# A change to a kernel

A Trainium2 kernel in raw Bass. Each change is traced through the code before it is run; then its result is given, and at the end why.

## The inputs

From the reference program:

~~~python
kernel_name = 'mk_seq_preln_d1_jaxref_r8_34a9e8'
~~~

The reference program's inputs, by name, type and shape:

~~~text
L0_attn_x: float32 [4, 1024, 128]
L0_attn_ln1_g: float32 [128]
L0_attn_ln1_b: float32 [128]
L0_attn_ln2_g: float32 [128]
L0_attn_ln2_b: float32 [128]
L0_attn_Wqkv: float32 [128, 384]
L0_attn_Wo: float32 [128, 128]
L0_attn_W1: float32 [128, 512]
L0_attn_b1: float32 [512]
L0_attn_W2: float32 [512, 128]
L0_attn_b2: float32 [128]
L0_ffn_Wq: float32 [128, 128]
L0_ffn_bq: float32 [128]
L0_ffn_Wk: float32 [128, 128]
L0_ffn_bk: float32 [128]
L0_ffn_Wv: float32 [128, 128]
L0_ffn_bv: float32 [128]
L0_ffn_Wo: float32 [128, 128]
L0_ffn_bo: float32 [128]
L0_ffn_Wg: float32 [128, 8]
L0_ffn_bg: float32 [8]
L0_ffn_W1: float32 [8, 128, 512]
L0_ffn_b1: float32 [8, 512]
L0_ffn_W2: float32 [8, 512, 128]
L0_ffn_b2: float32 [8, 128]
L0_ffn_g1: float32 [128]
L0_ffn_be1: float32 [128]
L0_ffn_g2: float32 [128]
L0_ffn_be2: float32 [128]
~~~

## The kernel

This version passes the check below. Parts that the changes do not touch are left out, as marked.

~~~python
from contextlib import ExitStack
import numpy as np
import concourse.bass as bass
from concourse import mybir
F32 = mybir.dt.float32
BF16 = mybir.dt.bfloat16
U32 = mybir.dt.uint32
I32 = mybir.dt.int32
ALU = mybir.AluOpType
ACT = mybir.ActivationFunctionType
AX = mybir.AxisListType
P = 128
B, S, D = 4, 1024, 128
H, DH = 16, 8
E, FF = 8, 512
# ... lines 16 to 18 left out
NQT = S // P
G = 512
GT = G // P
HALVES = S // G
GROUPS = B * HALVES
T = B * S
EPS = 1e-5
SCALE = float(DH) ** -0.5
LOW = -3.0e38
TOPK = 2
TILES = S // P
JOINED = 2
SECTIONS = B // JOINED
ST = JOINED * TILES
SIDES = 2
BLOCKS = TOPK * ST // SIDES + E - 1
SLOTS = BLOCKS * SIDES * P
ROW = 2 * FF + FC + D
W_BUFS = 4
X_RUN, X_BUFS = 2 * SIDES, 3
# ... lines 39 to 44 stand in the diff
KS = NS * DH
MAX_ROWS = 3
STORED = (0, 1, 2, 0)
Q_RUNS = ((0, 0, 2), (2, 0, 4))
K_RUNS = ((0, 0, 4), (4, 0, 2))
ROW_LOADS = 2 * (len(Q_RUNS) + len(K_RUNS))
M0, M1 = KS, KS + MAX_ROWS
HALF = P // 2
PAIRS = HG // 2
PARTS = PAIRS
NRING = 9
RING = 2 * NRING
QB = 3
# ... lines 58 to 105 left out
def build(nc, t, out):
    with ExitStack() as ctx:
        def sb(name, shape, dt=F32):
            return ctx.enter_context(nc.sbuf_tensor(name, shape, dt))
        def sem(name):
            return ctx.enter_context(nc.semaphore(name))
        dram = {}
        for n in (1, 2):
            dram[f"qk{n}"] = nc.dram_tensor(f"qk_parts{n}", [len(STORED), 2, NG, 2, DH, 2 * S], BF16, kind="Internal").ap()
            dram[f"o{n}"] = nc.dram_tensor(f"heads_out{n}", [NG, P, S], F32, kind="Internal").ap()
            dram[f"rcp{n}"] = nc.dram_tensor(f"reciprocals{n}", [B, H, S], F32, kind="Internal").ap()
        expert_d = nc.dram_tensor("expert_rows", [E, P, ROW], F32, kind="Internal").ap()
        xs_d = [nc.dram_tensor(f"sorted_in{i}", [SLOTS, D], F32, kind="Internal").ap() for i in range(SECTIONS)]
        pair_d = [nc.dram_tensor(f"pair_out{i}", [1 + PAIRED + SLOTS, D], F32, kind="Internal").ap() for i in range(SECTIONS)]
# ... lines 120 to 124 left out
        def tokens(dram_ap, b, half):
            return dram_ap[bass.ds(b * S + half * G, G), :].rearrange("(t p) d -> p t d", p=P)
# ... lines 127 to 131 left out
        rope = {n: sb(f"rope{n}", [P, 2, S]) for n in (1, 2)}
# ... lines 133 to 149 left out
        e_base = sb("e_base", [P, ST])
# ... lines 151 to 154 left out
        ones_b = sb("ones_b", [P, P], BF16)
# ... lines 156 to 160 left out
        unused_row = sb("unused_row", [P, PLACES])
        row_of = sb("row_of", [P, TOPK * ST], U32)
        place_of = sb("place_of", [P, TOPK * ST], U32)
        row_b = sb("row_b", [P, TOPK * ST], BF16)
        place_b = sb("place_b", [P, TOPK * ST], BF16)
        upper = sb("upper", [P, PLACES])
        pair_f = sb("pair_f", [P, PLACES])
        pairs = sb("pairs", [P, SECTIONS, PLACES], U32)
# ... lines 169 to 183 left out
        xsT = rope[2][:, 1, S - 2 * SIDES * P:S].rearrange("p (a s) -> p a s", a=2)
        xm = sb("xm", [P, GT, D])[:, :, :]
        gate = sb("gate", [P, ST, E])
        top = sb("top", [P, ST, 8])
        top_i = sb("top_i", [P, ST, 8], U32)
        top_f = sb("top_f", [P, TOPK, ST])
        gap = sb("gap", [P, ST])
        e2 = sb("e2", [P, ST])
        esum = sb("esum", [P, ST])
        pw = sb("pw", [P, SECTIONS, TOPK, ST])
        chosen = sb("chosen", [P, TOPK, ST, E])
        picked = sb("picked", [P, ST + 1, E], BF16)
# ... lines 196 to 200 left out
        slot_te = sb("slot_te", [P, ST, E])
        slot_pick = sb("slot_pick", [P, TOPK, ST, E])
        slots_f = sb("slots_f", [P, TOPK, ST])
        block_f = sb("block_f", [P, BLOCKS])
        slots = sb("slots", [P, SECTIONS, TOPK, ST], U32)
        passed = sb("passed", [P, BLOCKS, E - 1])
        block_expert = sb("block_expert", [P, SECTIONS, BLOCKS], I32)
        k_work = sb("k_work", [P, QB, 2 * S], BF16)
        k_rows = [k_work[:, i, :].rearrange("p (l s) -> p l s", l=2) for i in range(QB)]
        q_work = sb("q_work", [P, QB, 2 * S], BF16)
        q_rows = [q_work[:, i, :].rearrange("p (l s) -> p l s", l=2) for i in range(QB)]
        xz = sb("xz", [P, GT, D])[:, :, :]
        xa = sb("xa", [P, GT, D])[:, :, :]
        v_ones = [sb(f"v_ones{i}", [P, NQT, HG, 32]) for i in range(QB)]
# ... lines 215 to 236 left out
        max_T = sb("max_T", [HG * 3, S], BF16)
# ... lines 238 to 243 left out
        loaded = sem("loaded")
        loaded_late = sem("loaded_late")
        set_up = sem("set_up")
        loaded_rope = sem("loaded_rope")
        loaded_masks = sem("loaded_masks")
        ones_set = sem("ones_set")
        rcp_s = {x: sem(f"reciprocals_{x}") for x in ("in", "rcp", "out")}
        rows_made = sem("rows_made")
        zeroed = sem("zeroed")
        T_BANK, V_BANK, QK_BANK, QK_BANKS, WO_BANK = 3, 2, 4, 3, 7
        names = ("zT", "hT", "qk", "v", "v_kept", "products", "rot", "high", "rest", "middle", "low")
        project_s = {x: sem(f"project_{x}") for x in names}
        project_stored = [sem(f"project_stored{i}") for i in range(MAX_ROWS)]
        class Project:
# ... lines 258 to 317 left out
            def keep(self, act, n):
# ... lines 319 to 321 left out
                to = v_all[:, b * S:(b + 1) * S].rearrange("p (h k c) -> p k h c", h=H // HG, k=NQT)
                act.activation(to[:, half * GT:(half + 1) * GT, :, :],
                               bank[V_BANK].rearrange("p (k h c) -> p k h c", k=GT, h=H // HG),
                               ACT.Copy).then_inc(s["v_kept"], 1)
            def input(self, act, n):
# ... lines 327 to 333 left out
                else:
                    act.activation(hT[:, :], bank[T_BANK], ACT.Copy).then_inc(s["hT"], 1)
            def high(self, act, n):
# ... lines 337 to 340 left out
                act.activation(parts[:, 0, :, :], rot[:, :, :], ACT.Copy).then_inc(s["high"], 1)
            def middle(self, act, n):
# ... lines 343 to 347 left out
                act.activation(parts[:, 1, :, :], rest[:, :, :], ACT.Copy).then_inc(s["middle"], 1)
# ... lines 349 to 357 left out
        class Attention:
            def __init__(self, a):
# ... lines 360 to 377 left out
                self.s = {x: sem(f"attend{a}_{x}") for x in names}
                self.rows_in = [sem(f"attend{a}_rows_in{i}") for i in range(QB)]
                self.out = [sem(f"attend{a}_out{i}") for i in range(HALVES)]
            def buf_of(self, what, g, c):
                return chunk_buf[self.slot_of[what, g, c] % CHUNK_BUFS]
            def load(self, sp, i):
                buf = i % QB
                for part in range(MAX_ROWS):
                    sp.wait_ge(proj[self.a].stored[part], 16 * STORED.count(part) * (proj[self.a].base + HALVES * (i // HG + 1)))
                for i_qk, (tile, runs) in enumerate(((q_work, Q_RUNS), (k_work, K_RUNS))):
                    for par in range(2):
                        for slot, first, count in runs:
                            r = par * HALF + slot * DH
# ... lines 391 to 409 left out
            def sp_maxima(self, sp, i):
                sp.wait_ge(self.s["max_out"], i + 1)
                for j in range(HG):
                    pair, par = divmod(j, 2)
                    sp.dma_start(q_rows[i % QB][par * HALF + M0:par * HALF + M1, pair, :],
                                 max_T[MAX_ROWS * j:MAX_ROWS * j + MAX_ROWS, :]).then_inc(self.s["max_in"], 16)
            def sp(self, sp, between=None, before=None):
                self.sp_maxima(sp, 0)
                for i in range(NG - 1):
# ... lines 419 to 421 left out
                    if i + QB < NG:
                        sp.wait_ge(self.s["scores"], (i + 1) * self.ne)
                        self.load(sp, i + QB)
# ... lines 425 to 430 left out
            def pe(self, pe, front=None, between=None):
# ... lines 432 to 448 left out
                def chunk(g, c):
                    qt, pair, kh, width, masked = self.chunks[c]
                    q, k, to = q_rows[g % QB], k_rows[g % QB], self.buf_of("chunk", g, c)
                    if c == 0:
                        pe.wait_ge(self.rows_in[g % QB], 16 * ROW_LOADS * (g // QB + 1))
                    free(self.slot_of["chunk", g, c])
                    for par in range(2):
                        r = par * HALF
                        last = pe.matmul(to[:, par, 0:width], q[r:r + M0, pair, qt * P:(qt + 1) * P],
                                         k[r:r + M0, pair, kh * G:kh * G + width], start=True, stop=not masked)
                    if masked:
                        for half in range(2):
                            for par in range(2):
                                r, c0 = par * HALF, half * HALF
                                last = pe.matmul(to[:, par, width - P + c0:width], half_ident[r:r + HALF, half, :],
                                                 later_keys[r:r + HALF, half, c0:P], start=False, stop=half == 1)
# ... lines 465 to 473 left out
                def unit(i, u):
                    qh, kt, c0, masked, *_ = self.steps[u // PAIRS]
                    pair = u % PAIRS
                    q, k = q_rows[i % QB], k_rows[i % QB]
# ... lines 478 to 481 left out
                    for par in range(2):
                        r, e = par * HALF, first + par
# ... lines 484 to 489 left out
                    if masked:
                        for half in range(2):
                            for par in range(2):
                                r, c1 = par * HALF, (half + 1) * HALF
                                last = pe.matmul(to[par][:, 0:c1], half_ident[r:r + HALF, half, :],
                                                 later_keys_T[r:r + HALF, half, 0:c1], start=False, stop=half == 1)
                                if half:
                                    last.then_inc(s["scores"], 1)
                def values(i, v):
# ... lines 499 to 507 left out
                    for j in range(HG):
                        last = pe.matmul(bank[7][32 * j:32 * j + 32, c0 + part * w:c0 + (part + 1) * w],
                                         v_ones[i % QB][:, kt, j, :],
# ... lines 511 to 570 left out
            def act(self, act, between=None):
                s = self.s
                def maxima(g):
# ... lines 574 to 576 left out
                    act.activation(max_T[:, :], self.buf_of("transposes", g, 0)[:, 0, :].bitcast(BF16)[0:MAX_ROWS * HG, :],
                                   ACT.Copy).then_inc(s["max_out"], 1)
# ... lines 579 to 586 left out
                def values(i, v):
# ... lines 588 to 594 left out
                    act.activation(o_sums[:, qh, :], bank[7], ACT.Copy).then_inc(s["sums"], 1)
# ... lines 596 to 605 left out
            def pool(self, pool, between=None):
                s = self.s
                def v_in(g):
                    if g >= QB:
                        pool.wait_ge(s["values"], (g - QB + 1) * self.nv)
                    pool.wait_ge(proj[self.a].s["v_kept"], proj[self.a].base + HALVES * (g // HG + 1))
                    src = v_all[:, bass.ts(g, NQT * HG * DH)].rearrange("p (k j d) -> p k j d", k=NQT, j=HG)
                    pool.tensor_copy(v_ones[g % QB][:, :, :, 0:DH], src).then_inc(s["v_in"], 1)
# ... lines 614 to 631 left out
        first = {x: sem(f"first_{x}") for x in ("moments", "offset", "z", "ln")}
        x_here = [sem(f"first_x_here{i}") for i in range(3)]
        ln_out = [sem(f"first_ln_out{i}") for i in range(2)]
        mid = {x: sem(f"mid_{x}") for x in ("heads", "product", "xc", "moments_x", "offset_x", "xd",
                                            "T", "yT", "up", "gelu", "down", "with_b2", "xcx", "xf",
                                            "moments_z", "offset_z", "z", "zo", "xm", "x_out", "z_out", "fold", "folded")}
        heads_here = [sem(f"mid_heads_here{i}") for i in range(2)]
        rows_here = [sem(f"mid_rows_here{i}") for i in range(2)]
        FRONT = ("heads", "product", "xc", "moments", "offset", "xd", "T", "x1T", "x1",
                 "logits")
        end = {x: sem(f"end_{x}") for x in FRONT}
        end.update({x: sem(f"end_{x}") for x in ("gate", "gap", "e2", "picked", "ranks", "sort", "slots", "blocks", "marks", "inverse", "pairs", "counted",
                                                 "xs_T", "xsT", "up", "gelu", "down", "y",
                                                 "sum", "link", "tail_moments",
                                                 "tail_offset", "normal", "scaled", "weighted")})
        end_heads = [sem(f"end_heads_here{i}") for i in range(HALVES)]
        finished = [sem(f"end_finished{i}") for i in range(SETS)]
        end_out = [sem(f"end_stored{i}") for i in range(SETS)]
        w_here = [sem(f"end_w_here{i}") for i in range(W_BUFS)]
        xs_here = [sem(f"end_xs_here{i}") for i in range(X_BUFS)]
        scattered = [sem(f"end_scattered{i}") for i in range(2)]
        pairs_out = [sem(f"end_pairs_out{i}") for i in range(SECTIONS)]
        picked_up = [sem(f"end_picked_up{i}") for i in range(SETS)]
        LOAD_FROM = GROUPS - QB
        def transposes(pe, to, src):
            for g in range(GT):
                last = pe.transpose(to[:, g * P:(g + 1) * P], src[:, g, :], ident[:, :])
            return last
        def tile_of(i):
            return prob_slots[:, i, :].rearrange("p (t d) -> p t d", t=GT)
        f_x, f_ln, f_z = [tile_of(i) for i in range(3)], [tile_of(i) for i in (3, 4)], [tile_of(i) for i in (5, 6)]
        m_heads, m_rcp = [heads_in[:, i, :] for i in (0, 1)], [heads_in[:, i, :] for i in (2, 3)]
        m_ln, m_x = (heads_tok[:, :, :], xa), [front[:, i, :].rearrange("p (t d) -> p t d", t=GT) for i in (2, 3)]
        m_hidden, m_xf = prob_slots[:, 0:FC, :], tile_of(6)
        m_xd, m_xc = [front[:, i, :].rearrange("p (t d) -> p t d", t=GT) for i in (0, 1)]
        m_zo = tile_of(17)
        m_xcx = [o_sums[:, i, :].rearrange("p (t d) -> p t d", t=GT) for i in range(2)]
        e_heads, e_rcp = m_heads, m_rcp
        e_z = (heads_tok[:, :, :], xa)
# ... lines 671 to 674 left out
        y_picked = prob_slots[:, 0:TOPK * SETS, :].rearrange("p (k i) (t d) -> p k i t d", k=SETS, t=GT)
# ... lines 676 to 678 left out
        N_PAIRS = TOPK * ST
        spots = [tile[:, 0:N_PAIRS * P].rearrange("p (n r) -> p n r", r=P) for tile in (first_spots, prob_halves)]
        marks = [tile[:, 0:2 * N_PAIRS * PLACES].rearrange("p (n a c) -> p n a c", a=2, c=PLACES)
                 for tile in (first_marks, prob_halves[:, 4 * 2 * G:])]
        places = [tile[:, 0:N_PAIRS * PLACES].rearrange("p (n c) -> p n c", c=PLACES)
                  for tile in (k_work[:, 1, :], prob_halves[:, 8 * 2 * G:])]
        y_rows = [x[:, i, :].bitcast(F32) for x in (k_work, q_work) for i in range(QB)]
        y_kept = [x[:, i * SIDES * D:(i + 1) * SIDES * D] for x in y_rows for i in range(4)]
        y_late = [x[:, :, :, :].rearrange("p a b c -> p (a b c)")[:, i * SIDES * D:(i + 1) * SIDES * D]
                  for x in v_ones for i in range(4)]
        def y_of(m):
            section, j = divmod(m, BLOCKS)
            return (y_kept if section == 0 else y_late + y_kept)[j].rearrange("p (b d) -> p b d", b=SIDES)
# ... lines 692 to 699 left out
        def hidden(m, f):
            return bank[2 * (m % 2) + f // 2][:, f % 2 * SIDES * P:(f % 2 + 1) * SIDES * P]
# ... lines 702 to 721 left out
        for r in (0, HALF):
            for tile, x in ((half_ident, "ident_b"), (later_keys, "later_keys"), (later_keys_T, "later_keys_T")):
                masks.append((tile[r:r + HALF, :, :], t[x].rearrange("(h p) k -> p h k", h=2)))
# ... lines 725 to 727 left out
        late.append((b2_rows[:, 0, :], t["b2"].rearrange("(o d) -> o d", o=1).broadcast_to([P, D])))
        late.append((bo_rows[:, 0, :], t["bo"].rearrange("(o d) -> o d", o=1).broadcast_to([P, D])))
        late.append((bg_rows[:, 0, :], t["bg"].rearrange("(o e) -> o e", o=1).broadcast_to([P, E])))
# ... lines 731 to 733 left out
        for i, x in enumerate(("g1", "be1", "g2", "be2")):
            late.append((ln_rows[:, i, :], t[x].rearrange("(o d) -> o d", o=1).broadcast_to([P, D])))
# ... lines 736 to 738 left out
        for e in range(E):
# ... lines 740 to 743 left out
            made.append((expert_d[e, :, 2 * FF + FC:ROW], t["eb2"][e:e + 1, :].broadcast_to([P, D])))
        LATE_RUN, MADE_RUN = -(-len(late) // (NG - 2)), -(-len(made) // (NG - 2))
        def ready(eng):
            eng.wait_ge(loaded, 16 * len(early))
            eng.wait_ge(set_up, 1)
        def all_ready(eng):
            eng.wait_ge(loaded_masks, 16 * len(masks))
            eng.wait_ge(loaded_late, 16 * len(late))
        @block.sync
        def _(sp):
            def load_first(n):
                if n >= 3:
                    sp.wait_ge(first["ln"], n - 2)
                sp.dma_start(f_x[n % 3], tokens(x_in, *divmod(n, HALVES))).then_inc(x_here[n % 3], 16)
            load_first(0)
            for to, src in early:
                sp.dma_start(to, src).then_inc(loaded, 16)
            load_first(1)
            load_first(2)
            sp.dma_start(rope[1][:, :, :], t["rope1"]).then_inc(loaded_rope, 16)
            for n in range(GROUPS):
                sp.wait_ge(first["ln"], n + 1)
                sp.dma_start(tokens(x_ln_d, *divmod(n, HALVES)), f_ln[n % 2]).then_inc(ln_out[n % 2], 16)
                if n + 3 < GROUPS:
                    load_first(n + 3)
# ... lines 769 to 775 stand in the diff
                if n == 1:
                    for to, src in masks:
                        sp.dma_start(to, src).then_inc(loaded_masks, 16)
            def load_late(i):
                for to, src in late[LATE_RUN * i:LATE_RUN * (i + 1)]:
                    sp.dma_start(to, src).then_inc(loaded_late, 16)
                for to, src in made[MADE_RUN * i:MADE_RUN * (i + 1)]:
                    sp.dma_start(to, src).then_inc(rows_made, 16)
                if i == 0:
                    sp.wait_ge(set_up, 1)
                if i < B:
                    section, side = divmod(i, SIDES)
                    to = xs_d[section].rearrange("(k p) d -> p k d", p=P)[:, side * BLOCKS:(side + 1) * BLOCKS, :]
                    sp.dma_start(to, zeros[:, :, :].broadcast_to([P, BLOCKS, D])).then_inc(zeroed, 16)
            attend[1].sp(sp, between=load_late)
            def load_heads(n):
# ... lines 792 to 798 left out
                src = dram["rcp1"][b, :, half * G:(half + 1) * G].rearrange("h (o s) -> h o s", o=1).broadcast_to([H, DH, G])
# ... lines 800 to 835 left out
            def load_front(q, k):
# ... lines 837 to 848 left out
                src = dram["rcp2"][q, :, k * G:(k + 1) * G].rearrange("h (o s) -> h o s", o=1).broadcast_to([H, DH, G])
# ... lines 850 to 859 left out
                n = HALVES * q + k
                sp.wait_ge(finished[n % SETS], n // SETS + 1)
                sp.dma_start(tokens(x_out, q, k), e_xm[n % SETS]).then_inc(end_out[n % SETS], 16)
            def load_expert(m):
                section, j = divmod(m, BLOCKS)
                sp.wait_ge(end["blocks"], section + 1)
                if m >= W_BUFS:
                    sp.wait_ge(end["y"], m - W_BUFS + 1)
                which = sp.value_load(block_expert[0:1, section, j:j + 1], min_val=0, max_val=E - 1)
                sp.dma_start(expert[:, m % W_BUFS, :], expert_d[bass.ds(which, 1), :, :].rearrange("o p r -> (o p) r")
                             ).then_inc(w_here[m % W_BUFS], 16)
            def load_rows(section, i):
                u = X_LOADS * section + i
                count = min(X_RUN, BLOCKS * SIDES - X_RUN * i)
                if i == 0:
                    sp.wait_ge(scattered[section], 16 * TOPK * ST)
                if u >= X_BUFS:
                    before, r = divmod(u - X_BUFS, X_LOADS)
                    sp.wait_ge(end["xs_T"], BLOCKS * before + min(X_RUN // SIDES * (r + 1), BLOCKS))
                src = xs_d[section][X_RUN * i * P:(X_RUN * i + count) * P, :].rearrange("(k p) d -> p k d", p=P)
                sp.dma_start(xs_in[:, u % X_BUFS, 0:count, :], src).then_inc(xs_here[u % X_BUFS], 16)
            def load_pairs(q, k):
                n = HALVES * q + k
                section, batch = divmod(q, JOINED)
                sp.wait_ge(pairs_out[section], 16 * PLACES)
                if n >= SETS:
                    sp.wait_ge(end["sum"], GT * (n - SETS + 1))
                at = batch * TILES + k * GT
                rows = pair_d[section][1:1 + PAIRED, :].rearrange("(i t p) d -> i p t d", i=TOPK, p=P)
                for i in range(TOPK):
                    sp.dma_start(y_picked[:, n % SETS, i, :, :], rows[i, :, at:at + GT, :]).then_inc(picked_up[n % SETS], 16)
            def load_ahead(i):
                for q in range(FIRST):
                    if i == FRONT_GROUP[q] - 1:
                        for k in range(HALVES):
                            load_front(q, k)
                if i == NG - 2:
                    sp.wait_ge(mid["x_out"], 16 * GROUPS)
                    sp.wait_ge(rows_made, 16 * len(made))
                    for m in range(W_BUFS - 1):
# ... lines 900 to 907 left out
            for section in range(SECTIONS):
                for j in range(BLOCKS):
                    m = BLOCKS * section + j
                    if j == BLOCKS - 1 and section + 1 < SECTIONS:
                        for i in range(2):
                            load_rows(section + 1, i)
                    if m + W_BUFS - 1 < SECTIONS * BLOCKS:
# ... lines 915 to 926 left out
                load_pairs(*divmod(HALVES * (B - JOINED) + h, HALVES))
                load_x(*divmod(HALVES * (B - JOINED) + h, HALVES))
            for h in range(SETS):
                store_out(*divmod(HALVES * (B - JOINED) + h, HALVES))
            for h in range(SETS):
                sp.wait_ge(end_out[h], 16 * SECTIONS)
        @block.gpsimd
        def _(pool):
            pool.memset(e_base[:, :], float(np.exp(1.0)))
            pool.memset(zeros[:, :, :], 0.0)
            pool.memset(ones_b[:, :], 1.0)
            pool.memset(picked[:, ST, :], 0.0)
# ... lines 939 to 944 stand in the diff
                if n >= 2:
                    pool.wait_ge(first["ln"], n - 1)
                pool.tensor_tensor(first_rstd[:, k, :, :], first_var[:, k, :, :], minus_halves[:, :, :],
                                   ALU.pow).then_inc(first["offset"], 1)
                pool.wait_ge(first["offset"], 2 * n + 1)
                pool.tensor_tensor(first_offset[:, k, :, :], first_rstd[:, k, :, :],
                                   first_mean[:, k:k + 1, :].broadcast_to([P, 2, GT]), ALU.mult).then_inc(first["offset"], 1)
            first_root(0)
            first_root(1)
            for i in range(QB):
                pool.memset(v_ones[i][:, :, :, :], 1.0)
            for n in range(GROUPS):
# ... lines 957 to 961 left out
            def add_b2(n):
                pool.wait_ge(rows_here[n % 2], 32 * (n // 2 + 1))
                pool.tensor_tensor(m_x[n % 2], m_x[n % 2], b2_rows[:, :, :].broadcast_to([P, GT, D]),
# ... lines 965 to 977 left out
            def add_bo(n):
# ... lines 979 to 982 left out
                pool.tensor_tensor(m_zo, xz, bo_rows[:, :, :].broadcast_to([P, GT, D]), ALU.add).then_inc(mid["zo"], 1)
            def add_be2(n):
# ... lines 985 to 987 left out
                pool.tensor_tensor(xm, m_xf, ln_rows[:, 3:4, :].broadcast_to([P, GT, D]), ALU.add).then_inc(mid["xm"], 1)
# ... lines 989 to 1014 left out
            def first_x1(q, k):
                n = HALVES * q + k
                pool.wait_ge(end["xd"], n + 1)
                to = x1s[:, q, k * GT:(k + 1) * GT, :]
                pool.tensor_tensor(to, e_xd[k], ln_rows[:, 0:1, :].broadcast_to([P, GT, D]), ALU.mult).then_inc(end["scaled"], 1)
                pool.wait_ge(end["scaled"], n + 1)
                pool.tensor_tensor(to, to, ln_rows[:, 1:2, :].broadcast_to([P, GT, D]), ALU.add).then_inc(end["x1"], 1)
            def end_root(q, k):
                n = HALVES * q + k
                pool.wait_ge(end["moments"], 4 * n + 4)
                if q:
                    pool.wait_ge(end["xd"], n - 1)
                pool.tensor_tensor(rstd[:, k, :], ve[:, k, :], minus_half[:, :], ALU.pow).then_inc(end["offset"], 1)
                pool.wait_ge(end["offset"], 2 * n + 1)
                pool.tensor_tensor(offset[:, k, :], rstd[:, k, :], minus_mean[:, k, :], ALU.mult).then_inc(end["offset"], 1)
            def shares(section):
                pool.wait_ge(end["gap"], section + 1)
                pool.tensor_tensor(e2[:, :], e_base[:, :], gap[:, :], ALU.pow).then_inc(end["e2"], 1)
            def scatter(section, first, last):
                if first == 0:
                    pool.wait_ge(end["slots"], section + 1)
                    if section == 0:
                        pool.wait_ge(zeroed, 16 * B)
                for tile in range(first, last):
# ... lines 1039 to 1044 stand in the diff
            def give_out(m):
                section, j = divmod(m, BLOCKS)
                if j == 0:
                    pool.wait_ge(end["pairs"], section + 1)
# ... lines 1049 to 1054 stand in the diff
                n = HALVES * q + k
                pool.wait_ge(end["tail_moments"], 4 * n + 4)
                if q:
                    pool.wait_ge(end["normal"], n - 1)
                pool.tensor_tensor(tail_rstd[:, k, :], tail_ve[:, k, :], minus_half[:, :], ALU.pow).then_inc(end["tail_offset"], 1)
                pool.wait_ge(end["tail_offset"], 2 * n + 1)
                pool.tensor_tensor(tail_offset[:, k, :], tail_rstd[:, k, :], tail_mean[:, k, :],
                                   ALU.mult).then_inc(end["tail_offset"], 1)
            def fronts(i, point):
                for q in range(FIRST):
                    for k in range(HALVES):
                        if (i, point) == ((FRONT_GROUP[q], 0) if q < JOINED else (NG - 2, 1)):
                            first_scale(q, k)
                for q in range(FIRST):
                    for k in range(HALVES):
                        if (i, point) == (FRONT_GROUP[q], 0):
                            end_root(q, k)
                        if q < JOINED and (i, point) == (FRONT_GROUP[q], 1):
                            first_x1(q, k)
                if (i, point) == (SORT_GROUP, 0):
                    shares(0)
                for part in range(4):
                    if (i, point) == (SORT_GROUP + part // 2, 1 + part % 2):
                        scatter(0, part * ST // 4, (part + 1) * ST // 4)
            attend[2].pool(pool, fronts)
            for j in range(2):
                give_out(j)
            for k in range(HALVES):
                end_root(B - 1, k)
            for j in range(2, 6):
                give_out(j)
            shares(1)
            scatter(1, 0, ST)
            for j in range(6, BLOCKS):
                give_out(j)
            for j in range(BLOCKS):
                for h in range(HALVES * JOINED):
                    if j == ROOT_AT[h]:
                        tail_root(*divmod(h, HALVES))
                give_out(BLOCKS + j)
            def tail_finish(n):
                h = n % SETS
                pool.wait_ge(end["normal"], n + 1)
                pool.wait_ge(picked_up[h], 48 * (n // SETS + 1))
                pool.tensor_tensor(e_sum[h], e_sum[h], ln_rows[:, 2:3, :].broadcast_to([P, GT, D]), ALU.mult).then_inc(end["weighted"], 1)
                pool.wait_ge(end["weighted"], h + 1)
                pool.tensor_tensor(e_xm[h], e_sum[h], e_xm[h], ALU.add).then_inc(finished[h], 1)
            for h in range(SETS):
                tail_root(*divmod(SETS + h, HALVES))
# ... lines 1104 to 1106 left out
        def _(pe):
# ... lines 1108 to 1142 left out
            def first_x(i, u):
                if (i, u) == (NG - 1, FOLD_UNIT):
                    all_ready(pe)
                    pe.wait_ge(attend[1].s["chunk_max"], NG * attend[1].nc)
                    pe.matmul(bank[V_BANK][:, 0:P], bv_col[:, :].broadcast_to([P, P]), w_o[2][:, :], start=True,
                              stop=True).then_inc(mid["fold"], 1)
                    pe.wait_ge(end["counted"], 1)
                    pe.matmul(bank[V_BANK][:, P:2 * P], ones_b[:, :], before_b[:, :], start=True, stop=True).then_inc(mid["fold"], 1)
# ... lines 1151 to 1199 left out
            def ranks(section):
# ... lines 1201 to 1203 left out
                pe.matmul(to[:, 0:(ST + 1) * E], before_b[:, :], picked[:, :, :].rearrange("p t e -> p (t e)"),
                          start=True, stop=False)
                for i in range(ST):
                    last = pe.matmul(to[:, (i + 1) * E:(ST + 1) * E], ones_b[:, :],
                                     picked[:, i:i + 1, :].broadcast_to([P, ST - i, E]), start=False, stop=i == ST - 1)
                last.then_inc(end["ranks"], 1)
            def invert(section):
# ... lines 1211 to 1213 left out
                n = TOPK * ST
                for i in range(n):
                    last = pe.matmul(inverse_bank(section)[:, 0:2 * PLACES], spots[section][:, i, :], marks[section][:, i, :, :].rearrange("p a c -> p (a c)"),
                                     start=i == 0, stop=i == n - 1)
                last.then_inc(end["inverse"], 1)
            def turn_rows(m):
                section, j = divmod(m, BLOCKS)
                i, at = divmod(SIDES * j, X_RUN)
# ... lines 1222 to 1225 left out
                for side in range(SIDES):
                    last = pe.transpose(bank[X_BANK][:, side * P:(side + 1) * P], xs_in[:, u % X_BUFS, at + side, :], ident[:, :])
# ... lines 1228 to 1239 left out
            def down(m):
# ... lines 1241 to 1243 left out
                for side in range(SIDES):
                    for f in range(FC):
                        last = pe.matmul(bank[Y_BANK][:, side * P:(side + 1) * P], h_block[:, m % 2, f, side * P:(side + 1) * P],
# ... lines 1247 to 1261 left out
            for section in range(SECTIONS):
                for j in range(BLOCKS):
                    m = BLOCKS * section + j
                    up(m)
                    if m + 1 < SECTIONS * BLOCKS:
# ... lines 1267 to 1269 left out
                    if section + 1 < SECTIONS:
# ... lines 1271 to 1281 left out
            down(SECTIONS * BLOCKS - 1)
        @block.vector
        def _(dve):
            def first_moments(n):
                k = n % 2
                dve.wait_ge(x_here[n % 3], 16 * (n // 3 + 1))
                for g in range(GT):
                    last = dve.bn_stats(stats[:, k, g, :], f_x[n % 3][:, g, :])
                last.then_inc(first["moments"], 1)
                dve.wait_ge(first["moments"], 5 * n + 1)
                for g in range(GT):
                    last = dve.bn_aggr(mv[:, k, g, :], stats[:, k, g, :])
                last.then_inc(first["moments"], 1)
                dve.wait_ge(first["moments"], 5 * n + 2)
                if n >= 2:
                    dve.wait_ge(first["offset"], 2 * n - 2)
                mean, var = mv[:, k, :, 0], mv[:, k, :, 1]
# ... lines 1299 to 1306 stand in the diff
            for n in range(GROUPS):
                proj[1].rope(dve, n, n % HALVES)
                proj[1].rotate(dve, n)
                if n + 2 < GROUPS:
                    first_moments(n + 2)
                proj[1].residual(dve, n)
            attend[1].dve(dve)
            all_ready(dve)
            def scale_heads(n):
                dve.wait_ge(heads_here[n % 2], 32 * (n // 2 + 1))
                if n:
                    dve.wait_ge(mid["product"], n)
                dve.tensor_tensor(headsT[:, :], m_heads[n % 2], m_rcp[n % 2], ALU.mult).then_inc(mid["heads"], 1)
# ... lines 1320 to 1360 left out
            dve.tensor_scalar(unused_row[:, :], iota_b[:, 0:PLACES], float(P), row_id[:, :], ALU.mult, ALU.add).then_inc(end["counted"], 1)
# ... lines 1362 to 1378 left out
            dve.tensor_scalar(full_blocks[:, :], iota_e[:, :], float(SIDES * P), None, ALU.mult)
            this = iota_e[:, :].rearrange("p (e o) -> p e o", o=1).broadcast_to([P, E, E])
            other = iota_e[:, :].rearrange("p (o e) -> p o e", o=1).broadcast_to([P, E, E])
# ... lines 1382 to 1389 left out
            def end_moments(n, k, src, at, kept, sems):
# ... lines 1391 to 1436 left out
            def rows_of(i):
                return ln_rows[:, i:i + 1, :].broadcast_to([P, GT, D])
            def end_gate(q, k):
                n = HALVES * q + k
                dve.wait_ge(end["logits"], n + 1)
                at = q % JOINED * TILES + k * GT
                dve.tensor_tensor(gate[:, at:at + GT, :],
                                  front_bank("logits", q, k)[:, 0:GT * E].rearrange("p (t e) -> p t e", e=E),
                                  bg_rows[:, :, :].broadcast_to([P, GT, E]), ALU.add).then_inc(end["gate"], 1)
# ... lines 1446 to 1460 left out
            def choose(section):
# ... lines 1462 to 1464 left out
                link(dve.tensor_copy(top_f[:, :, :], top_i[:, :, 0:TOPK].rearrange("p t i -> p i t")))
                experts = iota_e[:, :].rearrange("p (o e) -> p o e", o=1).broadcast_to([P, ST, E])
                for i in range(TOPK):
                    last = dve.tensor_tensor(chosen[:, i, :, :], experts,
                                             top_f[:, i, :].rearrange("p (t o) -> p t o", o=1).broadcast_to([P, ST, E]),
# ... lines 1470 to 1473 left out
                dve.tensor_tensor(picked[:, 0:ST, :], chosen[:, 0, :, :], chosen[:, 1, :, :], ALU.add).then_inc(end["picked"], 1)
# ... lines 1475 to 1480 left out
            def sort(section):
# ... lines 1482 to 1488 left out
                within = rank_bank(section)[:, 0:ST * E].rearrange("p (t e) -> p t e", e=E)
                total = rank_bank(section)[:, ST * E:(ST + 1) * E].rearrange("p (e o) -> p e o", o=1)
                step(dve.tensor_tensor(compared[:, :, :], total.broadcast_to([P, E, TILES]),
                                       full_blocks[:, :].rearrange("p (o t) -> p o t", o=1).broadcast_to([P, E, TILES]), ALU.is_gt))
                step(dve.tensor_reduce(blocks_of[:, 0, :], compared[:, :, :], AX.X, ALU.add))
                step(dve.tensor_tensor(earlier[:, :, :], blocks_of[:, :, :].broadcast_to([P, E, E]), before_e[:, :, :], ALU.mult))
                step(dve.tensor_reduce(start_of[:, 0, :], earlier[:, :, :], AX.X, ALU.add))
                step(dve.scalar_tensor_tensor(slot_te[:, :, :], start_of[:, :, :].broadcast_to([P, ST, E]), float(SIDES * P), within,
                                              ALU.mult, ALU.add))
                for i in range(TOPK):
# ... lines 1499 to 1502 left out
                step(dve.tensor_tensor(end_of[:, :, :], start_of[:, :, :], blocks_of[:, :, :], ALU.add))
                ids = block_ids[:, :, :].rearrange("p a e -> p (a e)")[:, 0:BLOCKS].rearrange("p (j o) -> p j o", o=1)
                step(dve.tensor_tensor(passed[:, :, :], ids.broadcast_to([P, BLOCKS, E - 1]),
                                       end_of[:, :, 0:E - 1].broadcast_to([P, BLOCKS, E - 1]), ALU.is_ge))
                step(dve.tensor_reduce(block_f[:, :], passed[:, :, :], AX.X, ALU.add))
                dve.tensor_copy(block_expert[:, section, :], block_f[:, :]).then_inc(end["blocks"], 1)
            def keep_rows(m):
                dve.wait_ge(end["xs_T"], m + 1)
                if m >= 2:
                    dve.wait_ge(end["up"], m - 1)
                dve.tensor_copy(xsT[:, m % 2, :], bank[X_BANK][:, 0:SIDES * P]).then_inc(end["xsT"], 1)
            def keep_y(m):
                section, j = divmod(m, BLOCKS)
                dve.wait_ge(end["down"], m + 1)
                if section and j == KEPT:
                    dve.wait_ge(pairs_out[0], 16 * PLACES)
                bias = expert[:, m % W_BUFS, 2 * FF + FC:ROW].rearrange("p (o d) -> p o d", o=1).broadcast_to([P, SIDES, D])
                dve.tensor_tensor(y_of(m), bank[Y_BANK][:, 0:SIDES * D].rearrange("p (b d) -> p b d", b=SIDES), bias,
                                  ALU.add).then_inc(end["y"], 1)
            def spot_ids(section):
                if section:
                    dve.wait_ge(end["inverse"], section)
                pair_slots = slots[:, section, :, :].rearrange("p i t -> p (i t)")
                dve.wait_ge(end["slots"], section + 1)
                dve.tensor_scalar(row_of[:, :], pair_slots, P - 1, None, ALU.bitwise_and)
                link(dve.tensor_scalar(place_of[:, :], pair_slots, 7, None, ALU.logical_shift_right))
                dve.tensor_copy(row_b[:, :], row_of[:, :])
                link(dve.tensor_copy(place_b[:, :], place_of[:, :]))
            def make_spots(section, i):
                n = N_PAIRS // 2
                rows = row_b[:, i * n:(i + 1) * n].rearrange("p (n o) -> p n o", o=1).broadcast_to([P, n, P])
                ids = iota_b[:, :].rearrange("p (o r) -> p o r", o=1).broadcast_to([P, n, P])
                dve.tensor_tensor(spots[section][:, i * n:(i + 1) * n, :], rows, ids, ALU.is_equal)
            def make_places(section):
                n = N_PAIRS
                at = place_b[:, :].rearrange("p (n o) -> p n o", o=1).broadcast_to([P, n, PLACES])
                ids = iota_b[:, 0:PLACES].rearrange("p (o c) -> p o c", o=1).broadcast_to([P, n, PLACES])
                link(dve.tensor_tensor(places[section], at, ids, ALU.is_equal))
                dve.tensor_scalar(marks[section][:, :, 0, :], places[section], row_id[:, :], None, ALU.mult)
            def make_marks(section):
                n = N_PAIRS
                groups = iota_b[:, 0:n].rearrange("p (n o) -> p n o", o=1).broadcast_to([P, n, PLACES])
                dve.tensor_tensor(marks[section][:, :, 1, :], places[section], groups, ALU.mult).then_inc(end["marks"], 1)
            def make_pairs(section):
                dve.wait_ge(end["inverse"], section + 1)
                link(dve.tensor_scalar(upper[:, :], inverse_bank(section)[:, PLACES:2 * PLACES], float(P), None, ALU.mult))
                dve.scalar_tensor_tensor(pair_f[:, :], inverse_bank(section)[:, 0:PLACES], 0.0, unused_row[:, :], ALU.is_equal, ALU.mult)
                link(dve.tensor_tensor(upper[:, :], inverse_bank(section)[:, 0:PLACES], upper[:, :], ALU.add))
                link(dve.tensor_tensor(pair_f[:, :], pair_f[:, :], upper[:, :], ALU.add))
                dve.tensor_copy(pairs[:, section, :], pair_f[:, :]).then_inc(end["pairs"], 1)
            def combine(q, k):
# ... lines 1554 to 1561 left out
                for g in range(GT):
                    tile = k * GT + g
                    at = batch * TILES + tile
                    last = dve.scalar_tensor_tensor(e_sum[h][:, g, :], y_picked[:, h, 0, g, :], pw[:, section, 0, at:at + 1],
                                                    x1s[:, q, tile, :], ALU.mult, ALU.add)
                link(last)
                for g in range(GT):
                    at = batch * TILES + k * GT + g
                    dve.scalar_tensor_tensor(e_sum[h][:, g, :], y_picked[:, h, 1, g, :], pw[:, section, 1, at:at + 1],
# ... lines 1571 to 1619 left out
            for section in range(SECTIONS + 1):
                for j in range(BLOCKS):
                    m = BLOCKS * section + j
                    if section < SECTIONS:
# ... lines 1624 to 1626 left out
                        if m + 1 < SECTIONS * BLOCKS:
# ... lines 1628 to 1630 left out
                    if section + 1 < SECTIONS:
# ... lines 1632 to 1645 left out
                    if 0 < m <= SECTIONS * BLOCKS:
                        keep_y(m - 1)
                    if section + 1 < SECTIONS:
# ... lines 1649 to 1671 left out
                    if section:
                        for h in range(SETS):
# ... lines 1674 to 1676 left out
                            if j == FINISH_AT[h] and (section < SECTIONS or h == SETS - 1):
                                finish(q, k)
        @block.scalar
        def _(act):
            def first_z(n):
                k = n % 2
                act.wait_ge(first["offset"], 2 * n + 2)
                if n >= 2:
                    act.wait_ge(proj[1].s["zT"], n - 1)
                for g in range(GT):
                    last = act.activation(f_z[k][:, g, :], f_x[n % 3][:, g, :], ACT.Identity,
                                          scale=first_rstd[:, k, 0, g:g + 1], bias=first_offset[:, k, 0, g:g + 1])
                last.then_inc(first["z"], 1)
            def first_ln(n):
                k = n % 2
                if n >= 2:
                    act.wait_ge(ln_out[k], 16 * (n // 2))
                for g in range(GT):
# ... lines 1695 to 1700 stand in the diff
            first_z(1)
            first_ln(0)
            first_ln(1)
            for n in range(GROUPS):
                proj[1].keep(act, n)
                if n + 1 < GROUPS:
                    proj[1].input(act, n + 1)
                proj[1].high(act, n)
                proj[1].middle(act, n)
                if n + 2 < GROUPS:
                    first_z(n + 2)
                    first_ln(n + 2)
# ... lines 1713 to 1809 left out
            for section in range(SECTIONS + 1):
                for j in range(BLOCKS):
                    if section < SECTIONS:
                        gelu(BLOCKS * section + j)
                    if section + 1 < SECTIONS:
# ... lines 1815 to 1823 left out
def _rope_tables(half_split):
    inv = (np.float32(10000.0) ** (-(np.arange(0, DH, 2, dtype=np.float32) / np.float32(DH)))).astype(np.float32)
    theta = np.arange(S, dtype=np.float32)[:, None] * inv[None, :]
    table = np.zeros((P, 2, S), np.float32)
# ... lines 1828 to 1841 left out
def kernel(**inputs):
# ... lines 1843 to 1877 left out
    out = nc.dram_tensor("out_x", (B, S, D), F32, kind="ExternalOutput").ap()
    build(nc, t, out)
    return run_bass_kernel_spmd(nc, [arrays], core_ids=[0]).results[0]["out_x"]
~~~

## The check

Each version is built for the chip and then run in the instruction-level simulator with its race detector on. The run must end, and the outputs must be finite and agree with the reference within bounds. A version can fail by a data race, a semaphore race, a deadlock, NaN or inf, wrong values, a read of memory that it has not written, or a refusal by the build. The simulator fills memory that was never written with NaN and refuses most reads of bytes that still belong to an earlier tile.

## Change 1, to the kernel above

~~~diff
--- before.py
+++ after.py
@@ -39,6 +39,7 @@
 PAIRED = TOPK * ST * P
 PLACES = BLOCKS * SIDES
 KEPT = 12
+ON_WAY = 4
 SETS = HALVES * JOINED
 X_LOADS = -(-BLOCKS * SIDES // X_RUN)
 NS = 6
@@ -769,7 +770,7 @@
                 proj[1].store(sp, n, 0)
                 if n >= LOAD_FROM:
                     if n == LOAD_FROM:
-                        sp.wait_ge(ones_set, 2)
+                        sp.wait_ge(ones_set, 2 * QB)
                     attend[1].load(sp, n - LOAD_FROM)
                 proj[1].store(sp, n, 1)
                 proj[1].store(sp, n, 2)
@@ -939,6 +940,9 @@
             pool.memset(minus_halves[:, :, :], -0.5)
             pool.memset(minus_half[:, :], -0.5).then_inc(set_up, 1)
             pool.wait_ge(set_up, 1)
+            for i in range(QB):
+                pool.memset(k_work[HALF + 32:P, i, :], 1.0).then_inc(ones_set, 1)
+            pool.wait_ge(ones_set, 2 * QB)
             def first_root(n):
                 k = n % 2
                 pool.wait_ge(first["moments"], 5 * n + 5)
@@ -1039,6 +1043,8 @@
                     if tile % GT == 0:
                         pool.wait_ge(end["x1"], HALVES * JOINED * section + tile // GT + 1)
                     for i in range(TOPK):
+                        if TOPK * tile + i >= ON_WAY:
+                            pool.wait_ge(scattered[section], 16 * (TOPK * tile + i - ON_WAY + 1))
                         pool.indirect_dma_start(xs_d[section], bass.IndirectOffsetOnAxis(slots[:, section, i, tile:tile + 1], 0),
                                                 x1s[:, JOINED * section + tile // TILES, tile % TILES, :], None
                                                 ).then_inc(scattered[section], 16)
@@ -1049,6 +1055,8 @@
                 pool.wait_ge(end["y"], m + 1)
                 for side in range(SIDES):
                     at = SIDES * j + side
+                    if at >= ON_WAY:
+                        pool.wait_ge(pairs_out[section], 16 * (at - ON_WAY + 1))
                     pool.indirect_dma_start(pair_d[section], bass.IndirectOffsetOnAxis(pairs[:, section, at:at + 1], 0),
                                             y_of(m)[:, side, :], None).then_inc(pairs_out[section], 16)
             def tail_root(q, k):
@@ -1299,8 +1307,6 @@
                 dve.tensor_scalar(first_var[:, k, 0, :], var, 1.0 + EPS, EPS * EPS, ALU.mult, ALU.add).then_inc(first["moments"], 1)
                 dve.tensor_scalar(first_var[:, k, 1, :], var, EPS, None, ALU.add).then_inc(first["moments"], 1)
                 dve.tensor_scalar(first_mean[:, k, :], mean, -1.0, None, ALU.mult).then_inc(first["moments"], 1)
-            for r in (0, HALF):
-                dve.memset(k_work[r + 32:r + HALF, :, :], 1.0).then_inc(ones_set, 1)
             first_moments(0)
             first_moments(1)
             dve.wait_ge(loaded_rope, 16)
@@ -1695,6 +1701,11 @@
                     last = act.activation(f_ln[k][:, g, :], f_x[n % 3][:, g, :], ACT.Identity,
                                           scale=first_rstd[:, k, 1, g:g + 1], bias=first_offset[:, k, 1, g:g + 1])
                 last.then_inc(first["ln"], 1)
+            act.wait_ge(set_up, 1)
+            for i in range(QB):
+                act.activation(k_work[32:HALF, i, :].rearrange("p (a s) -> p a s", s=P),
+                               ones_b[32:HALF, :].rearrange("p (o s) -> p o s", o=1).broadcast_to([HALF - 32, 2 * S // P, P]),
+                               ACT.Copy).then_inc(ones_set, 1)
             first_z(0)
             ready(act)
             proj[1].input(act, 0)
~~~

### Trace

1. The hunks in order.
 - New constant `ON_WAY = 4`.
 - SP's wait on `ones_set` goes from 2 to `2 * QB`.
 - Pool gains three memsets of `k_work[HALF + 32:P, i, :]`, each adding 1 to `ones_set`, and a wait for `2 * QB`.
 - `scatter` gains a wait on `scattered[section]` before each indirect DMA from number 4 on.
 - `give_out` gains the same kind of wait on `pairs_out[section]`.
 - DVE loses its two `k_work` memsets.
 - ACT gains a wait on `set_up` and three Copy activations from `ones_b` into `k_work[32:HALF, i, :]`, each adding 1 to `ones_set`.

2. Do the new writers cover the old bytes? The removed loop was `for r in (0, HALF): dve.memset(k_work[r + 32:r + HALF, :, :], 1.0)`, so partitions 32..63 and 96..127, all QB planes. With QB = 3, ACT writes 32..63 for i = 0, 1, 2 and Pool writes 96..127 for i = 0, 1, 2. The union is the same.

3. Are the ACT operands legal? `k_work[32:HALF, i, :]` is 32 partitions by 2 * S = 2048 bf16, viewed as 16 by 128. The source `ones_b[32:HALF, :]` is 32 by 128, viewed as 32, 1, 128 and broadcast to `[HALF - 32, 2 * S // P, P]` = 32, 16, 128. Shapes agree, both start at partition 32, and both are in SBUF. The Pool memset starts at 96 with 32 partitions in SBUF. Neither touches PSUM, so Pool's PSUM ban does not arise.

4. Is `ones_b` written before ACT reads it? Pool runs `pool.memset(ones_b[:, :], 1.0)` and later `pool.memset(minus_half[:, :], -0.5).then_inc(set_up, 1)`. Each Q7 core works its own 16 partitions in queue order, and the last memset completes only when every core has signalled, so set_up = 1 follows the `ones_b` bytes. `act.wait_ge(set_up, 1)` stands before the three activations and closes this.

5. Can the `ones_set` waits be met early or never? Increments are 3 from Pool plus 3 from ACT, 6 in all on the printed lines. Both waits ask for 2 * 3 = 6, which needs every increment, so no subset can satisfy them. Pool waits for ACT; ACT waits only for set_up, which Pool has already raised. No cycle. SP reaches its wait at n = 5 (LOAD_FROM = 8 - 3), after `first["ln"]` values that need Pool and ACT past this point. It ends.

6. Are the ones ordered with the later users of `k_work`? `attend[1].load` writes rows 0..KS-1 = 0..47 of each half over part of the ones; SP's wait for 6 precedes the first load. PE reads `k[r:r + M0...]` or beyond only after `rows_in`, whose DMAs SP issued after that wait. DVE's later `places` and `y_rows` writes come after its own part of the attention, behind the PE chain. DVE's deleted increments were only on `ones_set`, and the printed waits on it were retuned.

7. Now `scatter`. The lines are
 `if TOPK * tile + i >= ON_WAY: pool.wait_ge(scattered[section], 16 * (TOPK * tile + i - ON_WAY + 1))`
 and then the indirect DMA with `.then_inc(scattered[section], 16)`. First trips in section 0: tile 0, i = 0 and 1 are DMA 0 and 1; tile 1 gives 2 and 3; none waits. Tile 2, i = 0 is DMA 4: it waits for 16. At that moment four DMAs, 0..3, may be in flight, and each adds up to 16 to the same semaphore. DMA 5 waits for 32, with 1..4 possibly out. A middle trip: tile 8, i = 0 is DMA 16, waiting for 16 * 13 = 208. The last: tile 15, i = 1 is DMA 31, waiting for 16 * 28 = 448 of a maximum 31 * 16 = 496 so far.

8. Could this deadlock? Before DMA d, d * 16 increments are already issued and only 16 * (d - 3) are asked, so the wait is always reached. The semaphore only rises, with no clear printed. No hang.

9. Is the wait for 16 tied to DMA 0? The Trainium skill's DMA page says that a DMA's +16 is one post per SDMA engine, the 16 finishing independently, and warns that when two DMAs in flight share a semaphore, a wait for an earlier one's multiple can pass on a later one's early posts; it asks for one semaphore per in-flight slot. Here DMA 0 may have posted 13 while DMA 1 posted 3, and the count is 16. SWDGE posts from all 16 engines, so the page gives no exemption for Pool's queue. Nothing between DMA 0 and DMA 3 holds one back until another completes. Thus the value 16 can be reached by different increments.

10. Did the earlier code have such a wait on these two semaphores? The printed waits on `scattered` and `pairs_out` are `16 * TOPK * ST` = 512 and `16 * PLACES` = 736, the totals: 32 scatters, and BLOCKS = 32 / 2 + 7 = 23, times 2 = 46 pair DMAs. A total is met only by all. The streaming semaphores, such as `x_here[n % 3]`, `w_here[m % W_BUFS]` and `xs_here[u % X_BUFS]`, are split by slot. The intermediate counts are therefore new.

11. `give_out` repeats it: `pool.wait_ge(pairs_out[section], 16 * (at - ON_WAY + 1))`. For j = 0 and 1, at = 0..3 pass without a wait; j = 2, at = 4 waits for 16 with four outstanding; at = 45 waits for 672 of 720. Between j's, `pool.wait_ge(end["y"], m + 1)` orders against DVE, not against the earlier DMAs. The same ambiguity holds.

12. Does any data hang on the ambiguous waits? They only throttle. Readers of `xs_d` and `pair_d` still wait for totals, and slot rows are distinct, so values should not change. That leaves the detector's semaphore rule as the only way to fail here. Whether it treats one Pool queue's DMAs as finishing in order is not shown; the Trainium skill says that they are not ordered.

13. Weighing. The ones-row move closes: ranges, operand shapes, `set_up` and the total of 6 all agree. No deadlock, space or value fault appears. The finding is the throttle: from scatter DMA 4, and again from pair DMA 4, a wait for a partial count on a semaphore shared by four unordered DMAs. It is met first in `scatter(0, ...)`. The forecast is a semaphore race, with a pass left possible should the detector take the Pool queue as in order.

Verdict before the run: it fails with a semaphore race (chance of passing: 36 in 100).

### Result

The version failed with a semaphore race.

~~~text
SemaphoreRace: Pool (I-2398) waits for semaphore $247 end_scattered0 >= 16, which can be met by Pool (I-2386) (incremented it to 16) and also by Pool (I-2395) (incremented it to 64): on hardware the wait may pass after either.
~~~

## Trying a fix

Step 9 holds: I-2398 is the wait before scatter 4; I-2386, taking end_scattered0 to 16, is scatter 0, and I-2395, to 64, is scatter 3. The wait must count every issued increment. Step 11's pairs_out wait needs the same; full counts per batch keep ON_WAY without new semaphores.

~~~diff
--- before.py
+++ after.py
@@ -1044,6 +1044,6 @@
                         pool.wait_ge(end["x1"], HALVES * JOINED * section + tile // GT + 1)
                     for i in range(TOPK):
-                        if TOPK * tile + i >= ON_WAY:
-                            pool.wait_ge(scattered[section], 16 * (TOPK * tile + i - ON_WAY + 1))
+                        if TOPK * tile + i > 0 and (TOPK * tile + i) % ON_WAY == 0:
+                            pool.wait_ge(scattered[section], 16 * (TOPK * tile + i))
                         pool.indirect_dma_start(xs_d[section], bass.IndirectOffsetOnAxis(slots[:, section, i, tile:tile + 1], 0),
                                                 x1s[:, JOINED * section + tile // TILES, tile % TILES, :], None
@@ -1056,6 +1056,6 @@
                 for side in range(SIDES):
                     at = SIDES * j + side
-                    if at >= ON_WAY:
-                        pool.wait_ge(pairs_out[section], 16 * (at - ON_WAY + 1))
+                    if at > 0 and at % ON_WAY == 0:
+                        pool.wait_ge(pairs_out[section], 16 * at)
                     pool.indirect_dma_start(pair_d[section], bass.IndirectOffsetOnAxis(pairs[:, section, at:at + 1], 0),
                                             y_of(m)[:, side, :], None).then_inc(pairs_out[section], 16)
~~~

Before DMA 4, 8, 12 and so on, Pool waits for 16 times the number already issued, so every increment is needed and later ones are ordered after the wait. At most four stay in flight, and the totals 512 and 736 are unchanged. The DMAs waited for are already issued, so no deadlock should arise. The remaining risk is a second fault that the race hid, perhaps in the moved ones, but steps 2 to 6 close those. Chance of passing: 90 in 100.

The patched version passed the check.

The pass confirms that full-count waits satisfy the check, with the totals unchanged; the patched version was not run on a chip. It cures the fault, but a batch of four drains before the next starts, which gives up the sliding overlap. "At most four stay in flight" holds per semaphore only: `scatter(1, 0, ST)` can start while pair DMAs are out. No run tested the `pairs_out` hunk alone.

## Why change 1 failed

The rule comes from the message and from the DMA page of the Trainium skill: a wait must not be satisfiable by different increments while DMAs that share its semaphore are unordered. Before the change, the printed waits on these semaphores were totals that every DMA had to meet.

On a chip the wait may pass before DMA 0 lands, so the throttle is unreliable. No wrong data follows from the printed lines, because readers still wait for 512 or 736 (not run).

The trace in hindsight. Step 9 decided it, and step 10 holds as well: the partial counts were new.

The result settles step 12's doubt: the checker does not take Pool's DMAs as finishing in order. Step 11's second fault was not reported, and the patched version mends it with the first. That version keeps the move of the ones rows, so its pass is consistent with steps 2 to 6 but does not test them one by one. Step 6 on the later DVE writes and step 12 on distinct slot rows rested partly on left-out lines.

To carry over. When a change adds a throttling wait for a partial count on a semaphore shared by several DMAs, check whether more than one of them can be in flight then. If so, the wait is safe only when each increment that it does not count is ordered after the wait or after the increments that it counts. A count of all that has been issued so far, with the later DMAs issued after the wait, gives that, and so does one semaphore per in-flight slot.
